# Reordered attention prologue: mask, bias and small-constant loads split, first projections, value tiles and mask rows moved

A Trainium2 kernel in raw Bass, reviewed for correctness before it was run.

## The reference

~~~python
import numpy as np
import jax
import jax.numpy as jnp
def _softmax(x, axis=-1):
    return jax.nn.softmax(x, axis=axis)
def _gelu(x):
    return jax.nn.gelu(x, approximate=True)
def _silu(x):
    return jax.nn.silu(x)
def _sigmoid(x):
    return jax.nn.sigmoid(x)
def _layernorm(x, axis=-1, eps=1e-05):
    m = jnp.mean(x, axis=axis, keepdims=True)
    v = jnp.var(x, axis=axis, keepdims=True)
    return (x - m) / jnp.sqrt(v + eps)
def _scatter_add(tgt, idx, src, axis=0):
    return tgt.at[idx].add(src)
def _segment_sum(src, seg, n):
    return jax.ops.segment_sum(src, seg, n)
kernel_name = 'mk_xattn_ffn_d1_seqx_r2_3bbf11'
def setup_inputs(seed: int=0):
    np.random.seed(seed)
    _w = jnp.asarray
    def _rec_inputs():
        import jax
        import jax.numpy as jnp
        _rk = jax.random.key(seed)
        x = 7.22e-05 + 1 * jax.random.normal(jax.random.fold_in(_rk, 1), (8, 512, 512), jnp.float32)
        _lenS = 512 - jax.random.randint(jax.random.fold_in(_rk, 7), (8,), 0, max(1, 512 // 4) + 1, jnp.int32)
        _lenS2 = 512 - jax.random.randint(jax.random.fold_in(_rk, 8), (8,), 0, max(1, 512 // 4) + 1, jnp.int32)
        _ctx_1024P = jax.random.normal(jax.random.fold_in(_rk, 11), (8, 16, 512), jnp.float32)
        _ctx_1024c = jax.random.dirichlet(jax.random.fold_in(_rk, 511), 0.3 * jnp.ones((16,), jnp.float32), (8, 512))
        _ctx_1024t = jnp.einsum('bsk,bkd->bsd', _ctx_1024c, _ctx_1024P)
        _ctx_1024t = _ctx_1024t * jax.lax.rsqrt(jnp.mean(jnp.square(_ctx_1024t)) + 1e-12) * 0.953939
        ctx_1024 = 4.13588e-05 + 0.999923 * (_ctx_1024t + 0.3 * jax.random.normal(jax.random.fold_in(_rk, 611), (8, 512, 512), jnp.float32))
        _validS = jnp.arange(512)[None, :] < _lenS[:, None]
        _validS2 = jnp.arange(512)[None, :] < _lenS2[:, None]
        _causal = jnp.tril(jnp.ones((512, 512), dtype=bool))
        mask_BxS2_bf1 = jnp.ones((8, 512), dtype=bool)
        return (x, ctx_1024, mask_BxS2_bf1)
    x, ctx_1024, mask_BxS2_bf1 = _rec_inputs()
    def _L0_xattn_setup():
        import jax, jax.numpy as jnp
        import numpy as np
        N_HEADS = 16
        key = jax.random.key(seed)
        ks = jax.random.split(key, 12)
        b, s, qd, cd, md = (4, 1024, 512, 512, 512)
        inp = {'q': jax.random.normal(ks[0], (b, s, qd), jnp.float32), 'k': jax.random.normal(ks[1], (b, s, cd), jnp.float32), 'v': jax.random.normal(ks[2], (b, s, cd), jnp.float32), 'attention_mask': jnp.ones((b, s), dtype=bool), 'Wq': jax.random.normal(ks[3], (qd, md), jnp.float32) / np.sqrt(qd), 'bq': jnp.zeros((md,), jnp.float32), 'Wk': jax.random.normal(ks[4], (cd, md), jnp.float32) / np.sqrt(cd), 'bk': jnp.zeros((md,), jnp.float32), 'Wv': jax.random.normal(ks[5], (cd, md), jnp.float32) / np.sqrt(cd), 'bv': jnp.zeros((md,), jnp.float32), 'Wo': jax.random.normal(ks[6], (md, qd), jnp.float32) / np.sqrt(md), 'bo': jnp.zeros((qd,), jnp.float32)}
        return inp
    _L0_xattn_all = _L0_xattn_setup()
    _L0_xattn_in = {k: v for k, v in _L0_xattn_all.items() if k in ('Wq', 'bq', 'Wk', 'bk', 'Wv', 'bv', 'Wo', 'bo')}
    del _L0_xattn_all
    def _L0_ffn_setup():
        import jax, jax.numpy as jnp
        import numpy as np
        CAPACITY_FACTOR = 1.0
        key = jax.random.key(seed)
        ks = jax.random.split(key, 5)
        B, S, D, E, F = (2, 1024, 512, 8, 2048)
        x = jax.random.normal(ks[0], (B, S, D), dtype=jnp.float32)
        Ws = jax.random.normal(ks[1], (D, E), dtype=jnp.float32) * (1.0 / np.sqrt(D))
        bs = jnp.zeros((E,), dtype=jnp.float32)
        W1 = jax.random.normal(ks[2], (E, D, F), dtype=jnp.float32) * (1.0 / np.sqrt(D))
        b1 = jnp.zeros((E, F), dtype=jnp.float32)
        W2 = jax.random.normal(ks[3], (E, F, D), dtype=jnp.float32) * (1.0 / np.sqrt(F))
        b2 = jnp.zeros((E, D), dtype=jnp.float32)
        return {'x': x, 'Ws': Ws, 'bs': bs, 'W1': W1, 'b1': b1, 'W2': W2, 'b2': b2}
    _L0_ffn_all = _L0_ffn_setup()
    _L0_ffn_in = {k: v for k, v in _L0_ffn_all.items() if k in ('Ws', 'bs', 'W1', 'b1', 'W2', 'b2')}
    del _L0_ffn_all
    return {'x': x, 'ctx_1024': ctx_1024, 'mask_BxS2_bf1': mask_BxS2_bf1, 'L0_xattn_Wq': _L0_xattn_in['Wq'], 'L0_xattn_bq': _L0_xattn_in['bq'], 'L0_xattn_Wk': _L0_xattn_in['Wk'], 'L0_xattn_bk': _L0_xattn_in['bk'], 'L0_xattn_Wv': _L0_xattn_in['Wv'], 'L0_xattn_bv': _L0_xattn_in['bv'], 'L0_xattn_Wo': _L0_xattn_in['Wo'], 'L0_xattn_bo': _L0_xattn_in['bo'], 'L0_ffn_Ws': _L0_ffn_in['Ws'], 'L0_ffn_bs': _L0_ffn_in['bs'], 'L0_ffn_W1': _L0_ffn_in['W1'], 'L0_ffn_b1': _L0_ffn_in['b1'], 'L0_ffn_W2': _L0_ffn_in['W2'], 'L0_ffn_b2': _L0_ffn_in['b2']}
def reference(x, ctx_1024, mask_BxS2_bf1, L0_xattn_Wq, L0_xattn_bq, L0_xattn_Wk, L0_xattn_bk, L0_xattn_Wv, L0_xattn_bv, L0_xattn_Wo, L0_xattn_bo, L0_ffn_Ws, L0_ffn_bs, L0_ffn_W1, L0_ffn_b1, L0_ffn_W2, L0_ffn_b2):
    import jax
    import jax.numpy as jnp
    def _L0_xattn_ref(q, k, v, attention_mask, Wq, bq, Wk, bk, Wv, bv, Wo, bo):
        import jax, jax.numpy as jnp
        import numpy as np
        N_HEADS = 16
        b, s, _ = q.shape
        n = N_HEADS
        qh = (q @ Wq + bq).reshape(b, s, n, -1).transpose(0, 2, 1, 3)
        kh = (k @ Wk + bk).reshape(b, k.shape[1], n, -1).transpose(0, 2, 1, 3)
        vh = (v @ Wv + bv).reshape(b, v.shape[1], n, -1).transpose(0, 2, 1, 3)
        scale = qh.shape[-1] ** (-0.5)
        sim = jnp.einsum('bnid,bnjd->bnij', qh, kh) * scale
        inv = ~attention_mask
        neg = jnp.finfo(sim.dtype).min
        sim = jnp.where(inv[:, None, None, :], neg, sim)
        attn = jax.nn.softmax(sim, axis=-1)
        out = jnp.einsum('bnij,bnjd->bnid', attn, vh)
        out = out.transpose(0, 2, 1, 3).reshape(b, s, -1)
        return out @ Wo + bo
    def _L0_ffn_ref(x, Ws, bs, W1, b1, W2, b2):
        import jax, jax.numpy as jnp
        import numpy as np
        CAPACITY_FACTOR = 1.0
        B, S, D = x.shape
        E = Ws.shape[1]
        N = B * S
        k = int(CAPACITY_FACTOR * N / E)
        xf = x.reshape(N, D)
        route_prob = jax.nn.softmax(xf @ Ws + bs, axis=-1).T
        route_vals, routes = jax.lax.top_k(route_prob, k)
        xin = xf[routes]
        h = jax.nn.gelu(jnp.einsum('ekd,edf->ekf', xin, W1) + b1[:, None, :])
        out = jnp.einsum('ekf,efd->ekd', h, W2) + b2[:, None, :]
        out = out * route_vals[..., None]
        final = jnp.zeros((N, D), dtype=x.dtype).at[routes.reshape(-1)].add(out.reshape(-1, D))
        return final.reshape(B, S, D)
    x = x + _L0_xattn_ref(_layernorm(x, axis=-1), ctx_1024, ctx_1024, mask_BxS2_bf1, L0_xattn_Wq, L0_xattn_bq, L0_xattn_Wk, L0_xattn_bk, L0_xattn_Wv, L0_xattn_bv, L0_xattn_Wo, L0_xattn_bo)
    x = x + _L0_ffn_ref(_layernorm(x, axis=-1), L0_ffn_Ws, L0_ffn_bs, L0_ffn_W1, L0_ffn_b1, L0_ffn_W2, L0_ffn_b2)
    return x
_drawn_inputs = setup_inputs
def setup_inputs(seed=0):
    import zlib
    import numpy as np
    out = dict(_drawn_inputs(seed))
    spreads = {'L0_xattn_bq': (0.0, 0.1),
     'L0_xattn_bk': (0.0, 0.8),
     'L0_xattn_bv': (0.0, 0.1),
     'L0_xattn_bo': (0.0, 0.1),
     'L0_ffn_bs': (0.0, 0.28),
     'L0_ffn_b1': (0.0, 0.354),
     'L0_ffn_b2': (0.0, 0.1)}
    factors = {}
    for name, (base, spread) in spreads.items():
        noise = np.random.default_rng([zlib.crc32(name.encode()), seed]).standard_normal(out[name].shape)
        drawn = base * np.exp(spread * noise) if base else spread * noise
        out[name] = jnp.asarray(drawn.astype(out[name].dtype))
    for name, factor in factors.items():
        out[name] = (out[name] * factor).astype(out[name].dtype)
    return out
~~~

## The kernel before

This version passed the check below.

Parts that the change does not touch are left out, as marked.

~~~python
from contextlib import ExitStack
import concourse.bass as bass
from concourse import mybir
F32 = mybir.dt.float32
F32R = mybir.dt.float32r
BF16 = mybir.dt.bfloat16
F16 = mybir.dt.float16
I32 = mybir.dt.int32
U8 = mybir.dt.uint8
ALU = mybir.AluOpType
ACT = mybir.ActivationFunctionType
AX = mybir.AxisListType
P = 128
QUAD = 32
BANK = 512
MASKED = 2.0 ** 100
B, S, D = 8, 512, 512
H, DH = 16, 32
E, F = 8, 2048
N = B * S
K = N // E
DC = D // P
TB = S // P
KT = S // P
NT = N // P
HG = P // DH
GB = H // HG
NG = B * GB
NGEN = 7
NX = 4
NST = 3
NP_ = 6
NSTAT = 4
NSCORE = NG * KT * HG
ROW_MASK, ROWS_MAX, ROWS_ALL = 3 * DH, 3 * DH + 1, 3 * DH + 3
SCALE = float(DH) ** -0.5
EPS = 1e-5
def raw(ap):
    return ap.bitcast(F32)
class Waiter:
# ... lines 41 to 47 left out
class Agenda:
    def __init__(self):
# ... lines 50 to 67 left out
        self.ln_turn = {}
    def add(self, *step):
        if self.now < 0 or self.now >= NG:
            self.now += 1e-4
# ... lines 72 to 75 left out
            inside = 0 <= self.times[n] < NG
            return self.times[n] + (lags.get(self.steps[n][0], 0) if inside else 0)
        return [self.steps[n] for n in sorted(range(len(self.steps)), key=at)]
    def flush(self):
        while self.later:
            step = self.later.pop(0)
            self.bank_late = {b: s for b, s in self.bank_late.items() if s != step}
            self.add(*step)
            if step[0] == "proj_lo":
                for kind in ("keep_hi", "keep_lo", "stack_hi", "stack_lo"):
                    self.add(kind, *step[1:])
    def take_bank(self, key):
        i = next(k for k in self.bank_order if k not in self.bank_open)
        self.bank_order.remove(i)
        self.bank_order.append(i)
        if i in self.bank_late:
            self.flush()
        self.bank[key] = (i, self.bank_uses[i])
        self.bank_uses[i] += 1
        return i
    def put_late(self, key, step):
        self.bank_late[self.bank[key][0]] = step
        self.later.append(step)
# ... lines 99 to 109 left out
    def load(self, kind, b, t):
# ... lines 111 to 113 left out
        else:
            self.take_slot(("load", kind, b, t))
            self.add("load", kind, b, t)
    def csplit(self, b, c):
        self.add("csplit", b, c)
        self.later.append(("csplit_lo", b, c))
    def stats(self, b, t):
        self.take_ln(("x", b, t))
        self.add("stats", b, t)
    def turn(self, b, t):
        key = ("turn", b, t)
        self.take_bank(key)
        self.add(*key)
        self.put_late(key, ("turn_lo", b, t))
    def project(self, w, g, i):
        key = ("proj", w, g)
        if i == 0:
            self.bank_open.add(self.take_bank(key))
        self.add("proj", w, g, i)
        if i == DC - 1:
# ... lines 134 to 137 left out
            self.put_late(key, ("proj_lo", w, g))
    def with_bank(self, *step):
        self.take_bank(step)
        self.add(*step)
# ... lines 142 to 163 left out
            self.take_bank(("out", b, t))
        self.bank_open.discard(self.bank["out", b, t][0])
        self.take_ln(("x1", b, t))
        self.add("out", b, t)
    def load_wo(self, c):
        self.take_slot(("wo", c))
        self.add("load_wo", c)
def attention_agenda():
    a = Agenda()
    for t in range(TB):
        a.load("x", 0, t)
        a.load("c", 0, t)
    for t in range(TB):
        a.stats(0, t)
        a.csplit(0, t)
        a.add("norm", 0, t)
        a.flush()
        a.turn(0, t)
    a.flush()
    a.add("ones_rows", 0)
    a.add("small")
    for c in range(DC):
        a.add("wload", "k", c)
    a.add("mask")
    a.with_bank("scale")
    a.with_bank("bias")
    for c in range(DC):
        a.add("wsplit", "k", c)
    for c in range(DC):
        a.add("wload", "q", c)
    for c in range(DC):
        a.add("wsplit", "q", c)
    for c in range(DC):
        a.add("wload", "v", c)
    for w in "kq":
        for i in range(DC):
            a.project(w, 0, i)
            a.flush()
    a.add("ones_rows", 1)
    a.add("ones_rows", 2)
    for w in "kq":
        for i in range(DC):
            a.project(w, 1, i)
            a.flush()
    for h in range(HG):
        for t in range(TB):
            a.max_of(0, h, t)
        a.add("wsplit", "v", h)
        a.flush()
    a.max_rows(0)
    a.flush()
    a.add("recip", 0)
    a.with_bank("rden", 0)
    GAPS = 5 * KT
    K_AT = ((-0.02, 0.39), (0.05, 0.22), (0.05, 0.16), (-0.07, 0.12))
    Q_AT = ((0.42, 0.42), (0.22, 0.28), (0.18, 0.37), (0.12, 0.34))
    MAX_AT = ((-0.12, 0.59), (-0.07, 0.66), (-0.12, 0.62), (-0.17, 0.58))
    ROWS_AT = 0.74
    RECIP_AT, RDEN_AT, RDEN_IN_AT, OSPLIT_AT = -0.07, 0.28, 0.63, 0.17
    V_AT, V_NEXT_AT = (-0.02, 0.89), (0.33, 1.32)
    LOAD_C_AT, SPLIT_C_AT = (-0.26, 0.06), (0.34, 0.49)
    LOAD_X_AT, STATS_X_AT = (0.32, 0.63), (0.62, 0.99)
    NORM_X_AT, TURN_X_AT = (0.66, 1.08), (0.97, 1.16)
    HALF_AT, HALF_FOR = (("residual", 0.20), ("add_bias", 0.35), ("outa", 0.49)), 0.78
    LATE_AT = (("out", 0.18), ("x1_norm", 0.45), ("route", 0.56), ("logits", 0.67), ("back", 0.74))
    LATE_FOR = 0.74
    a.lags = {
        "sync": {"keep_hi": 0.02, "keep_lo": 0.05, "stack_hi": 0.08, "stack_lo": 0.12, "out": 0.02, "x1_norm": 0.00, "back": 0.12},
        "pool": {"load": 0.09, "residual": 0.00, "rden": 0.01, "rden_in": -0.07, "rows_lo": 0.01, "stats": 0.07, "out": 0.15,
                 "add_bias": -0.04},
        "act": {"turn": 0.00, "csplit": 0.00, "proj": 0.00, "rows": -0.06, "sum": 0.00, "score": 0.00, "osplit": 0.00,
                "logits": 0.00, "back": 0.00},
        "dve": {"stats": 0.02, "norm": 0.03, "turn_lo": 0.00, "csplit_lo": 0.05, "proj_lo": 0.00, "max": 0.00, "rows_lo": -0.01,
                "recip": 0.00, "rden": 0.04, "divide": 0.02, "v": 0.06, "route": -0.05, "osplit_lo": -0.03, "outa": 0.02,
                "out": 0.00, "x1_norm": 0.04, "back": 0.00},
    }
    places = []
    def place(start, span, calls):
        lo, hi = start + span[0], start + span[1]
        for k, call in enumerate(calls):
# ... lines 244 to 253 left out
    for i in range(NG):
# ... lines 255 to 257 left out
            place(i, Q_AT[r], [(a.project, "q", i + 2, c) for c in range(DC)])
        if i + 1 < NG:
            place(i, MAX_AT[r], [(a.max_of, i + 1, h, t) for h in range(HG) for t in range(TB)])
            place(i, (ROWS_AT, ROWS_AT), [(a.max_rows, i + 1)])
            place(i + 1, (RECIP_AT, RECIP_AT), [(a.add, "recip", i + 1)])
            place(i + 1, (RDEN_AT, RDEN_AT), [(a.with_bank, "rden", i + 1)])
        place(i, (RDEN_IN_AT, RDEN_IN_AT), [(a.add, "rden_in", i)])
        if i > 0:
            place(i, (OSPLIT_AT, OSPLIT_AT), [(a.osplit, i - 1)])
        if i == 0:
            place(i, V_AT, [(a.with_bank, "v", b, t) for t in range(TB)])
        if r == GB - 1 and b + 1 < B:
            place(i, V_NEXT_AT, [(a.with_bank, "v", b + 1, t) for t in range(TB)])
        if r == 0 and b > 0:
            for kind, at in LATE_AT:
                place(i, (at, at + LATE_FOR), [(late, kind, b - 1, t) for t in range(TB)])
        if r == 1 and b + 1 < B:
            place(i, LOAD_C_AT, [(a.load, "c", b + 1, c) for c in range(DC)])
            place(i, SPLIT_C_AT, [(a.csplit, b + 1, c) for c in range(DC)])
            place(i, LOAD_X_AT, [(a.load, "x", b + 1, t) for t in range(TB)])
# ... lines 278 to 331 left out
def attention_moe_kernel(nc, x, ctx_T, mask, Wq, bq, Wk, bk, Wv, bv, Wo, bo,
                         Ws, bs, W1, b1_T, W2, b2, out, hn_rows, mask_rows, rden_rows, qk_rows):
    ROW = hn_rows.shape[1]
# ... lines 335 to 337 left out
    W_IN = {"q": Wq, "k": Wk, "v": Wv}
    agenda = attention_agenda()
    steps = agenda.steps
    with ExitStack() as top:
        def sem(name):
            return top.enter_context(nc.semaphore(name))
        def sb(scope, name, shape, dt=F32):
            return scope.enter_context(nc.sbuf_tensor(name, shape, dt))
        ps_att = top.enter_context(nc.psum_tensor("ps_att", [P, BANK], F32))
        ps_gen = [top.enter_context(nc.psum_tensor(f"ps_gen{i}", [P, BANK], F32)) for i in range(NGEN)]
# ... lines 348 to 392 left out
        FB = 2 * P
        NPIECE = F // FB
        NF = F // P
        TT = K // P
        PIECES = E * NPIECE
        NR = 3
        A_N, B_N = QUAD, K // QUAD
        TOK0 = N // 2
        FIRST, REST = (0, 1), tuple(range(2, E))
        BITS = {FIRST: 3, REST: 2}
        SHIFTS = {g: list(range(30 - BITS[g], -1, -BITS[g])) for g in (FIRST, REST)}
# ... lines 404 to 448 left out
        ps_y = [p[:, :] for p in ps_gen[2:2 + TT]]
        ps_den = ps_gen[NGEN - 1]
        ps_tr = [ps_att, ps_den]
        s_full = [sem(f"s_full{i}") for i in range(NGEN)]
        s_drained = [sem(f"s_drained{i}") for i in range(NGEN)]
        s_ident = sem("s_ident")
        s_const = sem("s_const")
        s_ones_rows = [sem(f"s_ones_rows{i}") for i in range(NST)]
        s_ws0 = sem("s_ws0")
        s_small_in = sem("s_small_in")
        s_first_in = {kind: [sem(f"s_first_{kind}{i}") for i in range(TB)] for kind in "xc"}
        s_x_in = [sem(f"s_x_in{i}") for i in range(NX)]
        s_ln = sem("s_ln")
        s_rstd = sem("s_rstd")
        s_norm_x = sem("s_norm_x")
        s_norm_x1 = sem("s_norm_x1")
        s_turn_hi = sem("s_turn_hi")
        s_c_hi, s_c_lo = sem("s_c_hi"), sem("s_c_lo")
        s_w_in = [sem(f"s_w_in{i}") for i in range(NP_)]
# ... lines 468 to 499 left out
        def ps(*key):
            return ps_gen[agenda.bank[key][0]]
        def full(*key):
            i, use = agenda.bank[key]
            return s_full[i], use + 1
# ... lines 505 to 514 left out
        W_NO = {"k": 0, "q": 4, "v": 8, "o": 12}
# ... lines 516 to 551 left out
        MARK_AT = 2 + len(SHIFTS[REST])
        HOT_AT = {0: (1,), MARK_AT + 3: (2, 3), MARK_AT + 7: (4, 5), MARK_AT + 11: (6, 7)}
# ... lines 554 to 559 left out
        EARLY = 2
# ... lines 561 to 569 left out
        TAIL = 4
        BODY = len(order) - TAIL
# ... lines 572 to 580 left out
        def sync_program(e):
# ... lines 582 to 591 left out
            def load_b2(ex):
                k = ex % 2
                if ex >= 2:
                    on.wait_ge(s_yb, TT * (ex - 1))
                e.dma_start(b2_b[k][:, :], b2[ex:ex + 1, :].to_broadcast([P, D])).then_inc(s_b2[k], 16)
            for kind, *at in agenda.order_of(agenda.lags["sync"]):
                if kind == "first":
                    what, t = at
                    src = (x_tok if what == "x" else ctx_T[0])[t * P:(t + 1) * P, :]
                    e.dma_start(tile_in(what, 0, t), src).then_inc(s_first_in[what][t], 16)
                elif kind == "small":
                    e.dma_start(ws_sb[:, :, 0:E], Ws.rearrange("(c p) n -> p c n", p=P)).then_inc(s_small_in, 16)
                    e.dma_start(bs_b[:, :], bs.rearrange("(a n) -> a n", a=1).to_broadcast([P, E])).then_inc(s_small_in, 16)
                    e.dma_start(bo_b[:, :], bo.rearrange("(a n) -> a n", a=1).to_broadcast([P, D])).then_inc(s_small_in, 16)
                    for n, v in enumerate((bq, bk, bv)):
                        e.dma_start(bias_rows[n * DC:(n + 1) * DC, :], v.rearrange("(c p) -> c p", p=P)).then_inc(s_small_in, 16)
                    e.dma_start(mask_u8, mask).then_inc(s_small_in, 16)
                elif kind == "wload":
                    w, c = at
                    n = W_NO[w] + c
                    if n >= NP_:
                        on.wait_ge(s_w_hi, n - NP_ + 1)
                        on.wait_ge(s_w_lo, n - NP_ + 1)
                    e.dma_start(stage_of(w, c)[:, :], W_IN[w][c * P:(c + 1) * P, :]).then_inc(s_w_in[n % NP_], 16)
                elif kind == "mask":
                    on.wait_ge(s_mask, 1)
                    e.dma_start(raw(mask_rows), mask_neg).then_inc(s_mask_store, 16)
                elif kind == "keep_hi":
                    w, g = at
                    if g >= 2:
                        on.wait_ge(s_stack_hi[w][(g - 2) % NST], 32 * ((g - 2) // NST + 1))
                    on.wait_ge(s_proj_hi[w], g + 1)
                    e.dma_start(kept(w, g, 0), raw(qk[w, "hi"][:, :])).then_inc(s_kept_hi[w], 16)
                elif kind == "keep_lo":
                    w, g = at
                    if g >= 2:
                        on.wait_ge(s_stack_lo[w][(g - 2) % NST], 16 * ((g - 2) // NST + 1))
                    on.wait_ge(*drained("proj", w, g))
                    e.dma_start(kept(w, g, 1), raw(qk[w, "lo"][:, :])).then_inc(s_kept_lo[w], 16)
                elif kind == "stack_hi":
                    w, g = at
                    k, b = g % NST, g // GB
                    stack = qst[k] if w == "q" else kst[k]
                    on.wait_ge(s_ones_rows[k], 2)
                    if g >= NST:
                        on.wait_ge(*full("score", g - NST, KT - 1, HG - 1))
                    if w == "k" and (g < NST or mask_rows_put(g) > mask_rows_put(g - NST)):
                        on.wait_ge(s_mask_store, 16)
                        src = raw(mask_rows[b:b + 1, :]).rearrange("p (a n) -> p a n", a=1).to_broadcast([1, HG, S])
                        e.dma_start(raw(stack[ROW_MASK:ROW_MASK + 1, :, :]), src).then_inc(s_mask_row[k], 16)
                    on.wait_ge(s_kept_hi[w], 16 * (g + 1))
                    for r in ((0, 2) if w == "q" else (0, 1)):
                        e.dma_start(raw(stack[r * DH:(r + 1) * DH, :, :]), kept_rows(w, g, 0)).then_inc(s_stack_hi[w][k], 16)
                elif kind == "stack_lo":
                    w, g = at
                    k = g % NST
                    stack, r = (qst[k], 1) if w == "q" else (kst[k], 2)
                    if g >= NST:
                        on.wait_ge(*full("score", g - NST, KT - 1, HG - 1))
                    on.wait_ge(s_kept_lo[w], 16 * (g + 1))
                    e.dma_start(raw(stack[r * DH:(r + 1) * DH, :, :]), kept_rows(w, g, 1)).then_inc(s_stack_lo[w][k], 16)
                elif kind == "piece_in":
                    for s, value in projections_done:
# ... lines 655 to 681 left out
        def gpsimd_program(e):
            on = Waiter(e)
            def rsqrt(key):
                turn, i = agenda.ln_turn[key], stat_slot(key)
                on.wait_ge(s_const, 1)
                on.wait_ge(s_ln, 3 * turn + 3)
                e.tensor_tensor(rstd[i][:, :], rstd[i][:, :], half[:, :], ALU.pow).then_inc(s_rstd, 1)
            def slot_free(key):
                was, *at = agenda.slot_before[key]
                if was == "first":
                    on.wait_ge(*full("turn", 0, at[2]))
                elif was == "load" and at[0] == "c":
                    on.wait_ge(s_c_hi, at[1] * DC + at[2] + 1)
                    on.wait_ge(s_c_lo, at[1] * DC + at[2] + 1)
                elif was == "load":
                    on.wait_ge(*full("turn", *at[1:]))
                elif was == "wo":
                    on.wait_ge(s_w_hi, W_NO["o"] + at[0] + 1)
                    on.wait_ge(s_w_lo, W_NO["o"] + at[0] + 1)
                else:
                    on.wait_ge(*full("route", *at))
                    on.wait_ge(s_hn_store[residual_slot(*at)], 16 * agenda.residual_no[tuple(at)])
            e.memset(ident[:, :], 0.0).then_inc(s_ident, 1)
# ... lines 705 to 708 left out
            for kind, *at in agenda.order_of(agenda.lags["pool"]):
                if kind == "stats":
                    rsqrt(("x", *at))
                elif kind == "ones_rows":
# ... lines 713 to 715 left out
                    if i > 0:
                        on.wait_ge(s_ws0, 1)
                    e.memset(raw(kst[i][ROW_MASK:P, :, :]), 1.0).then_inc(s_ones_rows[i], 1)
                    e.memset(raw(qst[i][ROW_MASK:P, :, :]), 1.0).then_inc(s_ones_rows[i], 1)
                elif kind == "small":
                    on.wait_ge(s_ones_rows[0], 2)
                    e.memset(ws_sb[:, :, E:QUAD], 0.0).then_inc(s_ws0, 1)
                elif kind == "load":
# ... lines 724 to 726 left out
                    src = (x_tok if what == "x" else ctx_T.rearrange("b d s -> (b d) s"))[(b * TB + t) * P:(b * TB + t + 1) * P, :]
                    e.dma_start(tile_in(what, b, t), src).then_inc(s_x_in[agenda.slot[key]], 16)
                elif kind == "load_wo":
                    c, = at
                    slot_free(("wo", c))
                    e.dma_start(stage_of("o", c)[:, :], Wo[c * P:(c + 1) * P, :]).then_inc(s_x_in[agenda.slot["wo", c]], 16)
                elif kind == "residual":
                    b, t = at
                    xs = residual_slot(b, t)
                    slot_free(("residual", b, t))
                    e.dma_start(x_in[xs][:, :], x_tok[(b * TB + t) * P:(b * TB + t + 1) * P, :]).then_inc(s_x_in[xs], 16)
                elif kind == "add_bias":
                    b, t = at
                    xs = residual_slot(b, t)
                    on.wait_ge(s_small_in, 16 * 7)
                    on.wait_ge(s_x_in[xs], 16 * agenda.load_no["residual", b, t])
                    e.tensor_tensor(x_in[xs][:, :], x_in[xs][:, :], bo_b[:, :], ALU.add).then_inc(s_x1, 1)
                elif kind == "out":
                    rsqrt(("x1", *at))
                elif kind == "tables":
                    for s, value in projections_done:
                        on.wait_ge(s, value)
                    n = 0
                    def made(instruction):
# ... lines 751 to 778 left out
                elif kind == "rden_in":
                    g, = at
                    on.wait_ge(s_rd_out, 16 * (g + 1))
                    on.wait_ge(s_mask_store, 16)
                    if g > 0:
                        on.wait_ge(s_nrm, g)
                    src = rden_rows[g % 2].rearrange("h (r n) -> h r n", r=1).to_broadcast([HG, DH, S])
                    e.dma_start(rden_b[:, :], src).then_inc(s_rd_in, 16)
                elif kind == "rows_lo":
                    g, = at
# ... lines 789 to 791 left out
                    for r in range(2):
                        dst = qst[k][ROWS_MAX + r:ROWS_MAX + r + 1, :, :].rearrange("p h (t n) -> p (h t) n", n=P)
                        e.dma_start(raw(dst), raw(max_rows[r])).then_inc(s_maxrow[k], 16)
            def gather(ex):
                for tt in range(TT):
# ... lines 797 to 823 left out
        def scalar_program(e):
# ... lines 825 to 928 left out
            for i, (ex, j) in enumerate(order):
                if i + 1 < len(order):
                    gelu(i + 1)
                if i == BODY - 1:
                    on.wait_ge(s_b2[ex % 2], 16 * (ex // 2 + 1))
                    for tt in range(TT):
                        e.activation(b2_scaled[tt][:, :], b2_b[ex % 2][:, :], ACT.Copy,
                                     scale=rows[(ex % 2) * TT + tt][:, D + ex:D + ex + 1]).then_inc(s_b2_scaled, 1)
                if j == NF - 1 and ex < E - 1:
                    for tt in range(TT):
# ... lines 939 to 946 left out
        def vector_program(e):
            on = Waiter(e)
            def statistics(key, src):
                turn, i = agenda.ln_turn[key], stat_slot(key)
                e.bn_stats(stat[i][:, :], src).then_inc(s_ln, 1)
                on.wait_ge(s_ln, 3 * turn + 1)
                e.bn_aggr(mv[i][:, :], stat[i][:, :]).then_inc(s_ln, 1)
                on.wait_ge(s_ln, 3 * turn + 2)
                e.tensor_scalar(rstd[i][:, :], mv[i][:, 1:2], EPS, None, ALU.add).then_inc(s_ln, 1)
            def normalise(key, tile, done):
                turn, i = agenda.ln_turn[key], stat_slot(key)
                on.wait_ge(s_rstd, turn + 1)
                e.tensor_scalar(tile, tile, mv[i][:, 0:1], rstd[i][:, 0:1], ALU.subtract, ALU.mult).then_inc(done, 1)
            for kind, *at in agenda.order_of(agenda.lags["dve"]):
# ... lines 961 to 967 left out
                elif kind == "turn_lo":
# ... lines 969 to 972 left out
                    e.tensor_tensor(lo[:, :, cols], ps("turn", b, t)[:, :].rearrange("p (c t) -> p c t", c=DC),
                                    raw(hi[:, :, cols]), ALU.subtract).then_inc(drained_sem("turn", b, t), 1)
                elif kind == "csplit_lo":
                    b, c = at
                    on.wait_ge(s_c_hi, b * DC + c + 1)
                    e.tensor_tensor(cT[1][:, c, :], tile_in("c", b, c), raw(cT[0][:, c, :]), ALU.subtract).then_inc(s_c_lo, 1)
                elif kind == "tables":
                    on.wait_ge(s_tables, TABLES)
                    for group in (FIRST, REST):
                        n, width = len(SHIFTS[group]), 1 << BITS[group]
                        e.tensor_tensor(offsets[group][:, :, :],
                                        count_of[:, 0:width].rearrange("p (k j) -> p k j", k=1).to_broadcast([P, n, width]),
                                        shift_of[group][:, :].rearrange("p (k j) -> p k j", j=1).to_broadcast([P, n, width]),
                                        ALU.logical_shift_left).then_inc(s_offsets, 1)
                elif kind == "mask":
                    on.wait_ge(s_small_in, 16 * 7)
                    e.tensor_scalar(mask_neg, mask_u8, 1.0, -MASKED, ALU.subtract, ALU.mult).then_inc(s_mask, 1)
                    e.memset(ones_b, -1.0).then_inc(s_any, 1)
                    e.reduce_max(mask_any[:, :], mask_u8, AX.X).then_inc(s_any, 1)
                    on.wait_ge(s_any, 2)
                    on.wait_ge(s_ident, 2)
                    e.tensor_scalar(mask_diag, ident[0:B, 0:B], mask_any[:, 0:1], None, ALU.mult).then_inc(s_any, 1)
                elif kind == "scale":
                    on.wait_ge(*full("scale"))
                    e.tensor_copy(keep_scale[:, :], ps("scale")[:, 0:B]).then_inc(drained_sem("scale"), 1)
                elif kind == "bias":
                    on.wait_ge(*full("bias"))
                    e.tensor_copy(bias_cols[:, DC:3 * DC], ps("bias")[:, DC:3 * DC])
                    e.tensor_scalar(bias_cols[:, 0:DC], ps("bias")[:, 0:DC], -SCALE, None, ALU.mult).then_inc(drained_sem("bias"), 1)
                elif kind == "wsplit":
                    w, c = at
                    n = W_NO[w] + c
                    on.wait_ge(s_w_hi, n + 1)
                    e.scalar_tensor_tensor(w_lo[w][:, c, :], stage_of(w, c)[:, :], -SCALE if w == "q" else 1.0, raw(w_hi[w][:, c, :]),
                                           ALU.mult, ALU.subtract).then_inc(s_w_lo, 1)
                elif kind == "proj_lo":
                    w, g = at
                    n = ("q", "k").index(w) * DC + g % GB
                    on.wait_ge(s_proj_hi[w], g + 1)
                    on.wait_ge(*drained("bias"))
                    if g > 0:
                        on.wait_ge(s_kept_lo[w], 16 * g)
                    e.scalar_tensor_tensor(qk[w, "lo"][:, :], ps("proj", w, g)[:, :], bias_cols[:, n:n + 1],
                                           raw(qk[w, "hi"][:, :]), ALU.add, ALU.subtract).then_inc(drained_sem("proj", w, g), 1)
                elif kind == "max":
                    g, h, t = at
                    on.wait_ge(*full("max", g, h, t))
                    if g >= 2:
                        on.wait_ge(*full("rows", g - 2))
                        on.wait_ge(*drained("max", g - 2, HG - 1, TB - 1))
                    e.tensor_reduce(nmax[g % 2][:, h * TB + t:h * TB + t + 1], ps("max", g, h, t)[:, :], AX.X, ALU.min
                                    ).then_inc(s_min, 1)
                elif kind == "rows_lo":
                    g, = at
                    on.wait_ge(s_nmax_hi, g + 1)
                    if g > 0:
                        on.wait_ge(s_maxrow[(g - 1) % NST], 32 * ((g - 1) // NST + 1))
                    e.scalar_tensor_tensor(max_rows[1], ps("rows", g)[0:HG * TB, 0:P], -1.0, raw(max_rows[0]),
                                           ALU.mult, ALU.subtract).then_inc(drained_sem("rows", g), 1)
                elif kind == "recip":
                    g, = at
                    on.wait_ge(*drained("max", g, HG - 1, TB - 1))
                    if g > 0:
                        on.wait_ge(*full("rden", g - 1))
                    e.reciprocal(rden[:, :], den[g % 2][:, :]).then_inc(s_rden, 1)
                elif kind == "rden":
                    g, = at
                    on.wait_ge(*full("rden", g))
                    if g > 0:
                        on.wait_ge(s_rd_out, 16 * g)
                    e.tensor_copy(rd_rows, ps("rden", g)[0:HG * TB, 0:P]).then_inc(drained_sem("rden", g), 1)
                elif kind == "divide":
                    g, = at
                    b, c4 = divmod(g, GB)
                    on.wait_ge(s_av, KT * (g + 1))
                    on.wait_ge(s_rd_in, 16 * (g + 1))
                    if g > 0:
# ... lines 1050 to 1250 left out
            def split_piece(n):
# ... lines 1252 to 1262 left out
                on.wait_ge(s_split, 4 * (n - EARLY) + 3)
                e.tensor_tensor(w2s[r][1][:, :, :], w2_raw[r][:, :, :], raw(w2s[r][0][:, :, :]), ALU.subtract).then_inc(s_split, 1)
            for n in range(EARLY):
                on.wait_ge(s_split_act, 2 * n + 1)
                e.tensor_tensor(w1s[n][1][:, :, :], w1_raw[n][:, :, :], raw(w1s[n][0][:, :, :]), ALU.subtract).then_inc(s_split_early, 1)
                on.wait_ge(s_split_act, 2 * n + 2)
                e.tensor_tensor(w2s[n][1][:, :, :], w2_raw[n][:, :, :], raw(w2s[n][0][:, :, :]), ALU.subtract).then_inc(s_split_early, 1)
            for tt in range(TT):
                rows_lo(0, tt)
# ... lines 1272 to 1298 left out
        def tensor_program(e):
            on = Waiter(e)
            on.wait_ge(s_ident, 2)
            for kind, *at in steps:
                if kind == "turn":
                    b, t = at
                    psum, tile = ps("turn", b, t), tile_in("x", b, t)
                    on.wait_ge(*free("turn", b, t))
                    on.wait_ge(s_norm_x, b * TB + t + 1)
                    for c in range(DC):
                        last = e.transpose(psum[:, c * P:(c + 1) * P], tile[:, c * P:(c + 1) * P], ident[:, :])
                    last.then_inc(full_sem("turn", b, t), 1)
                elif kind == "scale":
                    on.wait_ge(*free("scale"))
                    on.wait_ge(s_any, 3)
                    e.matmul(ps("scale")[:, 0:B], lhsT=ones_b, rhs=mask_diag, start=True, stop=True).then_inc(full_sem("scale"), 1)
                elif kind == "bias":
                    on.wait_ge(*free("bias"))
                    on.wait_ge(s_small_in, 16 * 7)
                    e.transpose(ps("bias")[:, 0:3 * DC], bias_rows, ident[0:3 * DC, 0:3 * DC]).then_inc(full_sem("bias"), 1)
                elif kind == "v":
                    b, t = at
                    cols = slice(t * P, (t + 1) * P)
                    on.wait_ge(*free("v", b, t))
                    on.wait_ge(s_c_lo, DC * (b + 1))
                    on.wait_ge(s_w_lo, W_NO["v"] + DC)
                    three(ps("v", b, t)[:, :], [((cT[0][:, c, cols], cT[1][:, c, cols]),
                                                 (w_hi["v"][:, c, :], w_lo["v"][:, c, :])) for c in range(DC)], e
                          ).then_inc(full_sem("v", b, t), 1)
                elif kind == "proj":
                    w, g, i = at
                    b, c4 = divmod(g, GB)
                    cols = slice(c4 * P, (c4 + 1) * P)
                    psum = ps("proj", w, g)[:, :]
                    src = xT if w == "q" else cT
                    wh, wl = w_hi[w][:, i, cols], w_lo[w][:, i, cols]
                    if i == 0:
                        on.wait_ge(*free("proj", w, g))
                        if w == "q":
                            on.wait_ge(*drained("turn", b, TB - 1))
                        else:
                            on.wait_ge(s_c_lo, DC * (b + 1))
                        on.wait_ge(s_w_lo, W_NO[w] + DC)
                    e.matmul(psum, lhsT=wh, rhs=src[0][:, i, :], start=(i == 0), stop=False)
                    e.matmul(psum, lhsT=wh, rhs=src[1][:, i, :], start=False, stop=False)
                    last = e.matmul(psum, lhsT=wl, rhs=src[0][:, i, :], start=False, stop=(i == DC - 1))
                    if i == DC - 1:
                        last.then_inc(full_sem("proj", w, g), 1)
                elif kind == "max":
                    g, h, t = at
                    k, use = g % NST, g // NST + 1
                    on.wait_ge(*free("max", g, h, t))
                    for w in "qk":
                        on.wait_ge(s_stack_hi[w][k], 32 * use)
                        on.wait_ge(s_stack_lo[w][k], 16 * use)
                    on.wait_ge(s_mask_row[k], 16 * mask_rows_put(g))
                    e.matmul(ps("max", g, h, t)[:, :], lhsT=qst[k][0:ROWS_MAX, h, t * P:(t + 1) * P], rhs=kst[k][0:ROWS_MAX, h, :],
                             start=True, stop=True).then_inc(full_sem("max", g, h, t), 1)
# ... lines 1357 to 1366 left out
                elif kind == "score":
                    g, kt, h = at
                    k = g % NST
                    on.wait_ge(*free("score", g, kt, h))
                    on.wait_ge(s_maxrow[k], 32 * (g // NST + 1))
                    e.matmul(ps("score", g, kt, h)[:, :], lhsT=kst[k][0:ROWS_ALL, h, kt * P:(kt + 1) * P], rhs=qst[k][0:ROWS_ALL, h, :],
                             start=True, stop=True).then_inc(full_sem("score", g, kt, h), 1)
                elif kind == "att":
                    g, kt = at
                    b, c4 = divmod(g, GB)
                    on.wait_ge(*drained("score", g, kt, HG - 1))
                    on.wait_ge(*drained("v", b, kt))
                    if kt == 0:
# ... lines 1380 to 1384 left out
                elif kind in ("outa", "osum", "out"):
# ... lines 1386 to 1390 left out
                    if kind != "out" or b < B - 1:
                        on.wait_ge(*free(*key))
                    on.wait_ge(s_ol, GB * b + stop)
                    on.wait_ge(s_w_lo, W_NO["o"] + DC)
                    for c in range(first, stop):
                        oh, ol = oT[0][:, c, cols], oT[1][:, c, cols]
# ... lines 1397 to 1405 left out
                    on.wait_ge(s_norm_x1, b * TB + t + 1)
                    for c in range(DC):
                        last = e.transpose(ps("route", b, t)[:, c * P:(c + 1) * P], x_in[xs][:, c * P:(c + 1) * P], ident[:, :])
                    last.then_inc(full_sem("route", b, t), 1)
                elif kind == "logits":
                    b, t = at
                    own = hnT_of(b * TB + t)
                    on.wait_ge(*free("logits", b, t))
                    on.wait_ge(*drained("route", b, t))
                    on.wait_ge(s_small_in, 16 * 7)
                    on.wait_ge(s_ws0, 1)
                    for c in range(DC):
                        last = e.matmul(ps("logits", b, t)[c * QUAD:(c + 1) * QUAD, 0:P], lhsT=ws_sb[:, c, :], rhs=own[:, c, :],
                                        start=True, stop=True)
                    last.then_inc(full_sem("logits", b, t), 1)
                elif kind == "back":
                    b, t = at
                    on.wait_ge(*free("back", b, t))
                    on.wait_ge(*drained("logits", b, t))
                    e.transpose(ps("back", b, t)[:, 0:P], hnT_of(b * TB + t)[:, 0, :], ident[:, :]).then_inc(full_sem("back", b, t), 1)
            def count(group, k):
                ne, nc_ = len(group), 1 << BITS[group]
# ... lines 1428 to 1534 left out
        TABLES = 15
# ... lines 1536 to 1551 left out
_INS = ['x', 'ctx_1024', 'mask_BxS2_bf1', 'L0_xattn_Wq', 'L0_xattn_bq', 'L0_xattn_Wk', 'L0_xattn_bk', 'L0_xattn_Wv',
        'L0_xattn_bv', 'L0_xattn_Wo', 'L0_xattn_bo', 'L0_ffn_Ws', 'L0_ffn_bs', 'L0_ffn_W1', 'L0_ffn_b1', 'L0_ffn_W2',
        'L0_ffn_b2']
def kernel(**inputs):
# ... lines 1556 to 1560 left out
    for name in _INS:
# ... lines 1562 to 1567 left out
        args.append(nc.dram_tensor(f"in_{name}", a.shape, mybir.dt.from_np(a.dtype), kind="ExternalInput").ap())
    b, s, d = inputs['x'].shape
    e = inputs['L0_ffn_Ws'].shape[1]
    out = nc.dram_tensor("out_x", (b, s, d), F32, kind="ExternalOutput").ap()
    hn_rows = nc.dram_tensor("hn_rows", (b * s, d + e), F32, kind="Internal").ap()
    mask_rows = nc.dram_tensor("mask_rows", inputs['mask_BxS2_bf1'].shape, F32R, kind="Internal").ap()
    rden_rows = nc.dram_tensor("rden_rows", (2, 4, s), F32, kind="Internal").ap()
    qk_rows = nc.dram_tensor("qk_rows", (2, 2, 2, 128, s), F32, kind="Internal").ap()
# ... lines 1576 to 1579 left out
~~~

## The change

The change shortens the start of the attention phase. The mask, the bias rows and the remaining small constants each get their own load step and semaphore, so the first projections no longer wait for all of them. LayerNorm, context splits, transposes and weight splits of batch 0 are interleaved, and the first projections wait per weight chunk. Mask rows become their own step on the sync queue, the value tiles of batch 0 move ahead of the first score group, and the routing weights and remaining biases load after the critical inputs.

~~~diff
--- before.py
+++ after.py
@@ -81,10 +81,15 @@
             step = self.later.pop(0)
             self.bank_late = {b: s for b, s in self.bank_late.items() if s != step}
             self.add(*step)
             if step[0] == "proj_lo":
-                for kind in ("keep_hi", "keep_lo", "stack_hi", "stack_lo"):
-                    self.add(kind, *step[1:])
+                w, g = step[1:]
+                self.add("keep_hi", w, g)
+                self.add("keep_lo", w, g)
+                if w == "k" and g >= 2 and (g < NST or g // GB != (g - NST) // GB):
+                    self.add("mask_row", g)
+                self.add("stack_hi", w, g)
+                self.add("stack_lo", w, g)
     def take_bank(self, key):
         i = next(k for k in self.bank_order if k not in self.bank_open)
         self.bank_order.remove(i)
         self.bank_order.append(i)
@@ -169,47 +174,66 @@
         self.take_slot(("wo", c))
         self.add("load_wo", c)
 def attention_agenda():
     a = Agenda()
+    a.add("mask")
     for t in range(TB):
         a.load("x", 0, t)
         a.load("c", 0, t)
-    for t in range(TB):
-        a.stats(0, t)
-        a.csplit(0, t)
-        a.add("norm", 0, t)
-        a.flush()
-        a.turn(0, t)
-    a.flush()
-    a.add("ones_rows", 0)
-    a.add("small")
     for c in range(DC):
         a.add("wload", "k", c)
-    a.add("mask")
-    a.with_bank("scale")
-    a.with_bank("bias")
+    a.add("bias_in")
+    for c in range(DC):
+        a.add("wload", "q", c)
+    a.add("mask_out")
+    a.stats(0, 0)
+    for t in range(TB):
+        a.add("csplit", 0, t)
+        if t + 1 < TB:
+            a.stats(0, t + 1)
+        a.add("norm", 0, t)
+        a.take_bank(("turn", 0, t))
+        a.add("turn", 0, t)
+        a.add("csplit_lo", 0, t)
+    a.add("ones_rows", 0)
     for c in range(DC):
         a.add("wsplit", "k", c)
-    for c in range(DC):
-        a.add("wload", "q", c)
-    for c in range(DC):
+    a.with_bank("bias")
+    for t in range(TB):
+        a.add("turn_lo", 0, t)
+    for c in range(DC // 2):
         a.add("wsplit", "q", c)
+    for i in range(DC):
+        a.project("k", 0, i)
+    a.flush()
+    for c in range(DC // 2, DC):
+        a.add("wsplit", "q", c)
+    for i in range(DC):
+        a.project("q", 0, i)
+    a.flush()
+    a.add("mask_row", 0)
+    a.add("any")
+    a.with_bank("scale")
     for c in range(DC):
         a.add("wload", "v", c)
-    for w in "kq":
-        for i in range(DC):
-            a.project(w, 0, i)
-            a.flush()
     a.add("ones_rows", 1)
     a.add("ones_rows", 2)
+    a.add("small")
     for w in "kq":
         for i in range(DC):
             a.project(w, 1, i)
-            a.flush()
+        a.flush()
+        if w == "k":
+            a.add("mask_row", 1)
+            for c in range(DC):
+                a.add("wsplit", "v", c)
+    a.with_bank("v", 0, 0)
+    a.with_bank("v", 0, 1)
     for h in range(HG):
         for t in range(TB):
             a.max_of(0, h, t)
-        a.add("wsplit", "v", h)
+        if h < TB // 2:
+            a.with_bank("v", 0, TB // 2 + h)
         a.flush()
     a.max_rows(0)
     a.flush()
     a.add("recip", 0)
@@ -219,17 +243,17 @@
     Q_AT = ((0.42, 0.42), (0.22, 0.28), (0.18, 0.37), (0.12, 0.34))
     MAX_AT = ((-0.12, 0.59), (-0.07, 0.66), (-0.12, 0.62), (-0.17, 0.58))
     ROWS_AT = 0.74
     RECIP_AT, RDEN_AT, RDEN_IN_AT, OSPLIT_AT = -0.07, 0.28, 0.63, 0.17
-    V_AT, V_NEXT_AT = (-0.02, 0.89), (0.33, 1.32)
+    V_NEXT_AT = (0.33, 1.32)
     LOAD_C_AT, SPLIT_C_AT = (-0.26, 0.06), (0.34, 0.49)
     LOAD_X_AT, STATS_X_AT = (0.32, 0.63), (0.62, 0.99)
     NORM_X_AT, TURN_X_AT = (0.66, 1.08), (0.97, 1.16)
     HALF_AT, HALF_FOR = (("residual", 0.20), ("add_bias", 0.35), ("outa", 0.49)), 0.78
     LATE_AT = (("out", 0.18), ("x1_norm", 0.45), ("route", 0.56), ("logits", 0.67), ("back", 0.74))
     LATE_FOR = 0.74
     a.lags = {
-        "sync": {"keep_hi": 0.02, "keep_lo": 0.05, "stack_hi": 0.08, "stack_lo": 0.12, "out": 0.02, "x1_norm": 0.00, "back": 0.12},
+        "sync": {"mask_row": 0.08, "keep_hi": 0.02, "keep_lo": 0.05, "stack_hi": 0.08, "stack_lo": 0.12, "out": 0.02, "x1_norm": 0.00, "back": 0.12},
         "pool": {"load": 0.09, "residual": 0.00, "rden": 0.01, "rden_in": -0.07, "rows_lo": 0.01, "stats": 0.07, "out": 0.15,
                  "add_bias": -0.04},
         "act": {"turn": 0.00, "csplit": 0.00, "proj": 0.00, "rows": -0.06, "sum": 0.00, "score": 0.00, "osplit": 0.00,
                 "logits": 0.00, "back": 0.00},
@@ -263,10 +287,8 @@
             place(i + 1, (RDEN_AT, RDEN_AT), [(a.with_bank, "rden", i + 1)])
         place(i, (RDEN_IN_AT, RDEN_IN_AT), [(a.add, "rden_in", i)])
         if i > 0:
             place(i, (OSPLIT_AT, OSPLIT_AT), [(a.osplit, i - 1)])
-        if i == 0:
-            place(i, V_AT, [(a.with_bank, "v", b, t) for t in range(TB)])
         if r == GB - 1 and b + 1 < B:
             place(i, V_NEXT_AT, [(a.with_bank, "v", b + 1, t) for t in range(TB)])
         if r == 0 and b > 0:
             for kind, at in LATE_AT:
@@ -454,9 +476,9 @@
         s_ident = sem("s_ident")
         s_const = sem("s_const")
         s_ones_rows = [sem(f"s_ones_rows{i}") for i in range(NST)]
         s_ws0 = sem("s_ws0")
-        s_small_in = sem("s_small_in")
+        s_small_in, s_bias_in, s_mask_in = sem("s_small_in"), sem("s_bias_in"), sem("s_mask_in")
         s_first_in = {kind: [sem(f"s_first_{kind}{i}") for i in range(TB)] for kind in "xc"}
         s_x_in = [sem(f"s_x_in{i}") for i in range(NX)]
         s_ln = sem("s_ln")
         s_rstd = sem("s_rstd")
@@ -602,19 +624,21 @@
                 elif kind == "small":
                     e.dma_start(ws_sb[:, :, 0:E], Ws.rearrange("(c p) n -> p c n", p=P)).then_inc(s_small_in, 16)
                     e.dma_start(bs_b[:, :], bs.rearrange("(a n) -> a n", a=1).to_broadcast([P, E])).then_inc(s_small_in, 16)
                     e.dma_start(bo_b[:, :], bo.rearrange("(a n) -> a n", a=1).to_broadcast([P, D])).then_inc(s_small_in, 16)
+                elif kind == "bias_in":
                     for n, v in enumerate((bq, bk, bv)):
-                        e.dma_start(bias_rows[n * DC:(n + 1) * DC, :], v.rearrange("(c p) -> c p", p=P)).then_inc(s_small_in, 16)
-                    e.dma_start(mask_u8, mask).then_inc(s_small_in, 16)
+                        e.dma_start(bias_rows[n * DC:(n + 1) * DC, :], v.rearrange("(c p) -> c p", p=P)).then_inc(s_bias_in, 16)
                 elif kind == "wload":
                     w, c = at
                     n = W_NO[w] + c
                     if n >= NP_:
                         on.wait_ge(s_w_hi, n - NP_ + 1)
                         on.wait_ge(s_w_lo, n - NP_ + 1)
                     e.dma_start(stage_of(w, c)[:, :], W_IN[w][c * P:(c + 1) * P, :]).then_inc(s_w_in[n % NP_], 16)
                 elif kind == "mask":
+                    e.dma_start(mask_u8, mask).then_inc(s_mask_in, 16)
+                elif kind == "mask_out":
                     on.wait_ge(s_mask, 1)
                     e.dma_start(raw(mask_rows), mask_neg).then_inc(s_mask_store, 16)
                 elif kind == "keep_hi":
                     w, g = at
@@ -627,19 +651,24 @@
                     if g >= 2:
                         on.wait_ge(s_stack_lo[w][(g - 2) % NST], 16 * ((g - 2) // NST + 1))
                     on.wait_ge(*drained("proj", w, g))
                     e.dma_start(kept(w, g, 1), raw(qk[w, "lo"][:, :])).then_inc(s_kept_lo[w], 16)
+                elif kind == "mask_row":
+                    g, = at
+                    k, b = g % NST, g // GB
+                    on.wait_ge(s_ones_rows[k], 2)
+                    on.wait_ge(s_mask_store, 16)
+                    if g >= NST:
+                        on.wait_ge(*full("score", g - NST, KT - 1, HG - 1))
+                    src = raw(mask_rows[b:b + 1, :]).rearrange("p (a n) -> p a n", a=1).to_broadcast([1, HG, S])
+                    e.dma_start(raw(kst[k][ROW_MASK:ROW_MASK + 1, :, :]), src).then_inc(s_mask_row[k], 16)
                 elif kind == "stack_hi":
                     w, g = at
-                    k, b = g % NST, g // GB
+                    k = g % NST
                     stack = qst[k] if w == "q" else kst[k]
                     on.wait_ge(s_ones_rows[k], 2)
                     if g >= NST:
                         on.wait_ge(*full("score", g - NST, KT - 1, HG - 1))
-                    if w == "k" and (g < NST or mask_rows_put(g) > mask_rows_put(g - NST)):
-                        on.wait_ge(s_mask_store, 16)
-                        src = raw(mask_rows[b:b + 1, :]).rearrange("p (a n) -> p a n", a=1).to_broadcast([1, HG, S])
-                        e.dma_start(raw(stack[ROW_MASK:ROW_MASK + 1, :, :]), src).then_inc(s_mask_row[k], 16)
                     on.wait_ge(s_kept_hi[w], 16 * (g + 1))
                     for r in ((0, 2) if w == "q" else (0, 1)):
                         e.dma_start(raw(stack[r * DH:(r + 1) * DH, :, :]), kept_rows(w, g, 0)).then_inc(s_stack_hi[w][k], 16)
                 elif kind == "stack_lo":
@@ -737,9 +766,9 @@
                     e.dma_start(x_in[xs][:, :], x_tok[(b * TB + t) * P:(b * TB + t + 1) * P, :]).then_inc(s_x_in[xs], 16)
                 elif kind == "add_bias":
                     b, t = at
                     xs = residual_slot(b, t)
-                    on.wait_ge(s_small_in, 16 * 7)
+                    on.wait_ge(s_small_in, 16 * 3)
                     on.wait_ge(s_x_in[xs], 16 * agenda.load_no["residual", b, t])
                     e.tensor_tensor(x_in[xs][:, :], x_in[xs][:, :], bo_b[:, :], ALU.add).then_inc(s_x1, 1)
                 elif kind == "out":
                     rsqrt(("x1", *at))
@@ -984,10 +1013,11 @@
                                         count_of[:, 0:width].rearrange("p (k j) -> p k j", k=1).to_broadcast([P, n, width]),
                                         shift_of[group][:, :].rearrange("p (k j) -> p k j", j=1).to_broadcast([P, n, width]),
                                         ALU.logical_shift_left).then_inc(s_offsets, 1)
                 elif kind == "mask":
-                    on.wait_ge(s_small_in, 16 * 7)
+                    on.wait_ge(s_mask_in, 16)
                     e.tensor_scalar(mask_neg, mask_u8, 1.0, -MASKED, ALU.subtract, ALU.mult).then_inc(s_mask, 1)
+                elif kind == "any":
                     e.memset(ones_b, -1.0).then_inc(s_any, 1)
                     e.reduce_max(mask_any[:, :], mask_u8, AX.X).then_inc(s_any, 1)
                     on.wait_ge(s_any, 2)
                     on.wait_ge(s_ident, 2)
@@ -1313,9 +1343,9 @@
                     on.wait_ge(s_any, 3)
                     e.matmul(ps("scale")[:, 0:B], lhsT=ones_b, rhs=mask_diag, start=True, stop=True).then_inc(full_sem("scale"), 1)
                 elif kind == "bias":
                     on.wait_ge(*free("bias"))
-                    on.wait_ge(s_small_in, 16 * 7)
+                    on.wait_ge(s_bias_in, 16 * 3)
                     e.transpose(ps("bias")[:, 0:3 * DC], bias_rows, ident[0:3 * DC, 0:3 * DC]).then_inc(full_sem("bias"), 1)
                 elif kind == "v":
                     b, t = at
                     cols = slice(t * P, (t + 1) * P)
@@ -1335,11 +1365,14 @@
                     if i == 0:
                         on.wait_ge(*free("proj", w, g))
                         if w == "q":
                             on.wait_ge(*drained("turn", b, TB - 1))
-                        else:
+                        elif b > 0:
                             on.wait_ge(s_c_lo, DC * (b + 1))
-                        on.wait_ge(s_w_lo, W_NO[w] + DC)
+                    if g == 0:
+                        if w == "k":
+                            on.wait_ge(s_c_lo, i + 1)
+                        on.wait_ge(s_w_lo, W_NO[w] + i + 1)
                     e.matmul(psum, lhsT=wh, rhs=src[0][:, i, :], start=(i == 0), stop=False)
                     e.matmul(psum, lhsT=wh, rhs=src[1][:, i, :], start=False, stop=False)
                     last = e.matmul(psum, lhsT=wl, rhs=src[0][:, i, :], start=False, stop=(i == DC - 1))
                     if i == DC - 1:
@@ -1411,9 +1444,9 @@
                     b, t = at
                     own = hnT_of(b * TB + t)
                     on.wait_ge(*free("logits", b, t))
                     on.wait_ge(*drained("route", b, t))
-                    on.wait_ge(s_small_in, 16 * 7)
+                    on.wait_ge(s_small_in, 16 * 3)
                     on.wait_ge(s_ws0, 1)
                     for c in range(DC):
                         last = e.matmul(ps("logits", b, t)[c * QUAD:(c + 1) * QUAD, 0:P], lhsT=ws_sb[:, c, :], rhs=own[:, c, :],
                                         start=True, stop=True)
~~~

## The check

The check is the build for the chip, then a run in the instruction-level simulator with its race detector on. The run must end, and the outputs must be finite and agree with the reference within bounds. The ways it can end:

A. it passes
B. a data race: two accesses to the same memory (SBUF, PSUM or DRAM) that nothing orders, a PSUM bank conflict among them
C. a semaphore race: a wait that different increments can meet, or an increment or clear that is not ordered with a wait and can change what the wait sees
D. deadlock or hang: instructions wait on each other for ever, whether the build finds the cycle, the simulator stops, or the run times out
E. NaN or inf turns up in an output or on the way
F. wrong values: finite, but they differ from the reference by more than the check allows
G. a read of memory that was never written or still holds another tile's data, or an access out of bounds
H. the build refuses the kernel: no space, an operand or instruction that the hardware rules do not allow, or a check of the builder such as low-precision accumulation
I. the chip stops the program with an error

## The review, before the run

**Semaphore split.** `s_small_in` now gets three DMAs (Ws, bs, bo), so 48, and `add_bias` and `logits` wait `16 * 3`. `s_bias_in` gets three, and the bias transpose waits 48. `s_mask_in` gets one, and the DVE mask step waits 16. DVE no longer waits on `s_small_in` itself. A later reader of `bs_b` is still ordered through `full("back")`, because PE waited for `s_small_in` at `logits`.

**Banks.** The four turns take banks 0 to 3, bias 4, k0 5, q0 6, and scale reuses 0. The `turn_lo` steps stand in the agenda before scale, so `free("scale")` can be met. The missing `put_late` for these turns does no harm.

**LayerNorm order.** Stats t+1 now precedes norm t. In the prologue `s_ln` is raised only by stats, in turn order, and Pool's `rsqrt` follows the same order. Four stat slots serve four tiles. Safe.

**First projections.** For g = 0, k waits `s_c_lo >= i + 1`, and both weights wait `s_w_lo >= W_NO[w] + i + 1`. By i = 3 all chunks are covered, and later groups inherit that on PE. q waits for `drained("turn", b, TB - 1)`, and DVE order covers the earlier three. DVE runs `wsplit q 2,3` after `proj_lo k 0`, which needs only k matmuls, so there is no cycle.

**Weight staging.** With six slots, q chunks 2 and 3 (n = 6, 7) wait for splits 1 and 2 of k. Neither ACT nor DVE needs `mask_out`, which sits behind those loads. Safe.

**Mask rows.** Groups 0 and 1 are explicit. Group 2 and later batch changes come from `flush`, matching the old put condition. Each still waits for `s_ones_rows`, the mask store and the old score use.

**keep_scale.** It is now written after bias, but DVE writes it before `rows_lo 0`. The first score matmul follows that through `s_maxrow`.

**Pool constants: the least trusted place.** The Pool program still has:

- `ones_rows i`: `if i > 0: on.wait_ge(s_ws0, 1)`, then the two memsets that raise `s_ones_rows[i]`.
- `small`: `on.wait_ge(s_ones_rows[0], 2)`, then `e.memset(ws_sb[:, :, E:QUAD], 0.0).then_inc(s_ws0, 1)`.

The only visible increment of `s_ws0` is in Pool's own `small` step. The old agenda gave `ones_rows 0`, `small`, then `ones_rows 1` and `2`, so the increment came first.

The new agenda gives `ones_rows 0`, …, `a.add("ones_rows", 1)`, `a.add("ones_rows", 2)`, `a.add("small")`. Prologue steps have increasing negative times, and `order_of` applies lags only inside `0 <= t < NG`. Pool's lag table names neither kind anyway. Pool therefore meets these steps in exactly that order.

Traced on Pool:

1. Ident setup, the four `rsqrt` and `ones_rows 0` run.
2. At `ones_rows 1` Pool waits for `s_ws0 >= 1` while the semaphore is 0.
3. The memset that would raise it lies two steps later in the same in-order stream, so it is never issued.

The sync engine issues its own `small` DMAs, but those raise `s_small_in`, not `s_ws0`. It then stops at `stack_hi` or `mask_row` for group 1, which wait for `s_ones_rows[1] >= 2`. Pool also never reaches `rows_lo 0`, so `s_maxrow[0]` stays 0. PE cannot start the first score matmul, and ACT and DVE starve after it.

No other engine raises `s_ws0` in the code shown. A second source is unlikely, since `logits` treats the value 1 as proof of this memset.

**Earlier failures.** Everything before this point keeps waits for its reads and reuses. The view `mask_u8` lives longer now, `ones_b` is used later, and their backing tile is not visible, so a small chance of a race remains. Values and NaNs are never reached.

A 3%, B 2%, C 1%, D 91%, E 0.5%, F 1%, G 1%, H 0.5%, I 0%.

Forecast: D

## The result

The version deadlocked.

~~~text
DeadlockException: Deadlock detected!
simulate(): machine quiescent with 37 timeline(s) still parked — deadlock:
  core 0 I-10305: parked on DeviceAcquire { device: Engine { engine: PE, component: WAIT_STAGE }, role: OTHER, parts: DeviceParts { mask: 65535, mode: 0 } }
  core 0 I-10305: parked on SemWait { wait: SyncWait { sync_type: semaphore, id: 179, ant_name: Some("s_maxrow0"), wait_mode: sem_ge_imm, wait_value: Some(32), wait_reg: None }, receive_overhead_ns: 29 }
  core 0 I-10307: parked on DeviceAcquire { device: Engine { engine: PE, component: WAIT_STAGE }, role: OTHER, parts: DeviceParts { mask: 65535, mode: 0 } }
  core 0 I-10311: parked on DeviceAcquire { device: Engine { engine: PE, component: WAIT_STAGE }, role: OTHER, parts: DeviceParts { mask: 65535, mode: 0 } }
  core 0 I-119: parked on SemWait { wait: SyncWait { sync_type: semaphore, id: 117, ant_name: Some("s_ones_rows1"), wait_mode: sem_ge_imm, wait_value: Some(2), wait_reg: None }, receive_overhead_ns: 0 }
  core 0 I-1219: parked on SemWait { wait: SyncWait { sync_type: semaphore, id: 119, ant_name: Some("s_ws0"), wait_mode: sem_ge_imm, wait_value: Some(1), wait_reg: None }, receive_overhead_ns: 35 }
  core 0 I-1220: parked on DeviceAcquire { device: Engine { engine: Pool, component: WAIT_STAGE }, role: OTHER, parts: DeviceParts { mask: 65535, mode: 0 } }
  core 0 I-1221: parked on DeviceAcquire { device: Engine { engine: Pool, component: WAIT_STAGE }, role: OTHER, parts: DeviceParts { mask: 65535, mode: 0 } }
  core 0 I-1222: parked on DeviceAcquire { device: Engine { engine: Pool, component: WAIT_STAGE }, role: OTHER, parts: DeviceParts { mask: 65535, mode: 0 } }
  core 0 I-1224: parked on DeviceAcquire { device: Engine { engine: Pool, component: WAIT_STAGE }, role: OTHER, parts: DeviceParts { mask: 65535, mode: 0 } }
  core 0 I-1226: parked on DeviceAcquire { device: Engine { engine: Pool, component: WAIT_STAGE }, role: OTHER, parts: DeviceParts { mask: 65535, mode: 0 } }
  core 0 I-2370: parked on SemWait { wait: SyncWait { sync_type: semaphore, id: 104, ant_name: Some("s_full4"), wait_mode: sem_ge_imm, wait_value: Some(5), wait_reg: None }, receive_overhead_ns: 8 }
  core 0 I-2372: parked on DeviceAcquire { device: Engine { engine: Activation, component: WAIT_STAGE }, role: OTHER, parts: DeviceParts { mask: 65535, mode: 0 } }
  core 0 I-2374: parked on DeviceAcquire { device: Engine { engine: Activation, component: WAIT_STAGE }, role: OTHER, parts: DeviceParts { mask: 65535, mode: 0 } }
[cut]
~~~

## The repair

A later version passed the same check. Against the failing version:

~~~diff
--- before.py
+++ after.py
@@ -209,21 +209,21 @@
         a.add("wsplit", "q", c)
     for i in range(DC):
         a.project("q", 0, i)
     a.flush()
     a.add("mask_row", 0)
     a.add("any")
     a.with_bank("scale")
     for c in range(DC):
         a.add("wload", "v", c)
+    a.add("small")
     a.add("ones_rows", 1)
     a.add("ones_rows", 2)
-    a.add("small")
     for w in "kq":
         for i in range(DC):
             a.project(w, 1, i)
         a.flush()
         if w == "k":
             a.add("mask_row", 1)
             for c in range(DC):
                 a.add("wsplit", "v", c)
     a.with_bank("v", 0, 0)
~~~

## Why

The fault is the order of three Pool steps in the prologue. In the failing version the agenda reads:

- `a.add("ones_rows", 1)`
- `a.add("ones_rows", 2)`
- `a.add("small")`

The Pool handler for `ones_rows` has `if i > 0:` and `on.wait_ge(s_ws0, 1)`. Only after that wait does it issue the two memsets that raise `s_ones_rows[i]`. The only increment of `s_ws0` in the printed code is in Pool's own `small` step: `e.memset(ws_sb[:, :, E:QUAD], 0.0).then_inc(s_ws0, 1)`.

Waiter and holder are therefore on one engine. The wait, in `ones_rows 1`, stands first; the memset that would satisfy it stands two steps later, behind `ones_rows 2`. The Pool stream is in order, so the memset never starts and `s_ws0` stays at 0.

The version before the change had `ones_rows 0`, `small`, then `ones_rows 1` and `2`. There the increment stood before the wait.

The tool's lines fit this:

- **Pool.** I-1219 is parked on `s_ws0` with `wait_value: Some(1)`. I-1220, I-1221, I-1222, I-1224 and I-1226 are parked on the Pool `WAIT_STAGE`. The only other printed wait on `s_ws0` is in PE's `logits`, a step that comes much later.
- **`s_ones_rows1`.** I-119 waits for 2, which the memsets of `ones_rows 1` would give. The printed waits on this semaphore are in the sync engine's `mask_row` and `stack_hi`. After `project("k", 1, …)`, `flush` adds `stack_hi` for group 1 before `a.add("mask_row", 1)`, so `stack_hi` should meet the wait first. The message does not name the step.
- **`s_maxrow0`.** PE's I-10305 waits for 32. In `score`, `on.wait_ge(s_maxrow[k], 32 * (g // NST + 1))` gives 32 on `s_maxrow[0]` for g = 0. The two DMAs that supply it are in Pool's `rows_lo`, which stands after the blocked step in Pool's order.
- **`s_full4`.** I-2370 waits for 5, with later instructions parked on the Activation `WAIT_STAGE`. The `full` semaphores are raised by PE, and PE is held at `s_maxrow0`.

So Pool waits for itself, and the other semaphore waits in the part of the list shown lead, directly or through one another, back to Pool.

The repair moves `a.add("small")` ahead of the two `ones_rows` steps and changes nothing else. Pool now meets `small` right after the steps that precede it. The wait there, `on.wait_ge(s_ones_rows[0], 2)`, is met by the two memsets of `ones_rows 0`, which stand earlier. The memset raises `s_ws0`, and `ones_rows 1` and `2` can proceed.

This is a cure: no wait is removed, and the increment now precedes the wait as it did originally. The sync engine also has a `small` branch, which issues the loads of Ws, bs and bo. No printed sync branch handles `ones_rows`, so sync's own order is unchanged, still directly after the `wload` steps for v.

The rest of the change stayed in the passing version: the split of `s_small_in`, the `mask_row` step, the per-chunk waits of the first projections and the early value tiles. None of it causes this deadlock.

The evidence leaves some points open. The list of 37 timelines is cut. The purpose of the `s_ws0` wait in `ones_rows` is not shown, so whether it could simply be dropped is unknown (not run). Which step I-2370 belongs to cannot be read from the message.

## On a chip

The fault would hang a chip too: the wait and its only shown increment are in one in-order Pool stream, with the wait first, so no timing can release it. This rests on the code and on the Trainium skill's page "Debugging Trainium Hangs", which lists an unsatisfiable set of semaphore waits as a cause of kernel hangs; a chip run is not shown (not run).

## The review in hindsight

The review was right in letter and cause. The deciding step was to ask who raises `s_ws0` and then to list the Pool steps in the new agenda's order: "The memset that would raise it lies two steps later in the same in-order stream, so it is never issued." It also checked that lags could not restore the old order, since they apply only when `0 <= t < NG`.

It foresaw the PE symptom as well: "Pool also never reaches `rows_lo 0`, so `s_maxrow[0]` stays 0." The tool shows `s_maxrow0` waiting for 32.

One detail was left loose. The review wrote that sync "stops at `stack_hi` or `mask_row` for group 1". The agenda decides this: `a.flush()` runs before `a.add("mask_row", 1)`, and `flush` adds `stack_hi` for group 1, so `stack_hi` comes first. That does not affect the forecast.

## What to carry to other kernels

When a change reorders steps that several engines share, rebuild each engine's own stream from the new order and, for every wait, find the increment that meets it. If the wait and its only increment are in the same in-order stream, the increment must stand first. A step that looks like mere loading on one engine may also have a branch on another engine that raises a semaphore, as `small` does on Pool here, so look up every handler of a step's name before moving it.
